# Two attention layers, a ternary feed-forward and a routed mixture of experts

A Trainium2 kernel in raw Bass, and a series of changes to it. Each change is traced through the code, then its result is given.

The kernel runs four batches of 512 tokens through `layers` and then passes all 2048 tokens through `experts`. In `layers` each engine has its own program: the tensor engine multiplies into eight PSUM banks, the scalar engine copies high parts and takes exponentials, the vector engine forms low parts, residuals and norms, and Pool computes reciprocal deviations and further low parts. Inside its `nc.Block()`, nothing but semaphores with absolute counts orders the engines, for example `xt_hi` and `xt_lo` for the two parts of the transposed activations `xt`. Near the end of `layers` the sync engine loads the weights of the first two expert steps into `wstage`, which lies over the first 3072 columns of `big`. The scalar engine and Pool split the first step into `w_first`, which lies after `wstage` in `big`.

## The inputs

The reference program's inputs, by name, type and shape:

~~~text
L0_attn_x: float32 [4, 512, 256]
L0_attn_Wq: float32 [256, 256]
L0_attn_Wk: float32 [256, 256]
L0_attn_Wv: float32 [256, 256]
L0_attn_Wo: float32 [256, 256]
L0_ffn_W_up: float32 [1024, 256]
L0_ffn_W_gate: float32 [1024, 256]
L0_ffn_W_down: float32 [256, 1024]
L1_attn_w_qkv: float32 [768, 256]
L1_attn_b_qkv: float32 [768]
L1_attn_w_out: float32 [256, 256]
L1_attn_b_out: float32 [256]
L1_ffn_gate_w: float32 [16, 256]
L1_ffn_gate_b: float32 [16]
L1_ffn_w1_shared: float32 [256, 176]
L1_ffn_w2_shared: float32 [176, 256]
L1_ffn_w3_shared: float32 [256, 176]
L1_ffn_w1_routed: float32 [16, 256, 176]
L1_ffn_w2_routed: float32 [16, 176, 256]
L1_ffn_w3_routed: float32 [16, 256, 176]
~~~

## The kernel

This version passes the check below. Parts that the changes do not touch are left out, as marked.

~~~python
from contextlib import ExitStack
import concourse.bass as bass
from concourse import mybir
ALU = mybir.AluOpType
ACT = mybir.ActivationFunctionType
F32 = mybir.dt.float32
F32R = mybir.dt.float32r
BF16 = mybir.dt.bfloat16
X = mybir.AxisListType.X
P = 128
D = 256
KH = D // P
B, T = 4, 512
TJ = T // P
NTOK = B * T
NH, HD = 16, 16
NP = NH // 2
HS = 64
Q_LO, K_LO, AUX = 16, 32, 48
FF = 1024
FM = FF // P
NE, EH = 16, 176
HID = NE * EH
TOP_K = 4
PAIR = 2 * P
NPAIRS = 1 + HID // PAIR
GROUP = 16
NEG = -1.0e30
EPS = 1e-5
TEPS = 1e-8
LOGIT_PAD = 20
XT_Z, XT_LN1, XT_LN2, XT_LN3 = range(4)
NXT = 4
XT_BANK = {XT_Z: 2, XT_LN1: 2, XT_LN2: 0, XT_LN3: 4}
XT0_BANK = 0
QK1_ORDER = (2, 3, 0, 1)
V_BANK = 2
WO_BANK = (4, 5, 0, 1)
HALF = T // 2
ROUTER_PARTS = 7
ROUTER_PAIR = 1
LN0_AGGR = 3
LAG = 2
T_BANK, PO_BANK = 6, 7
LOGIT_BANK = PO_BANK
TURN_AT = ((0, 0), (1, 1), (2, 1), (3, 1))
# ... lines 47 to 70 left out
ORDER = attention_order()
UNITS = [x for x in ORDER if x[0] in ("score", "scoreT")]
TURNS = [x for x in ORDER if x[0].startswith("turn")]
TURN_READS = {"turn_k": 2, "turn_q": 1, "turn_shifted_q": 1, "turn_out": 1}
N_TURN_READS = sum(TURN_READS[k] for k, _, _ in TURNS)
TERNARY_AT = ((4, 0), (5, 3), (7, 3))
ABS_AT = (("scoreT", 0, 0), ("scoreT", 1, 0), ("scoreT", 3, 0))
NORM3_AT = ORDER[0]
LOGITS_AT = ("turn_q", 0, 0)
TURN_LOGITS_AT = ("score", 0, 1)
Z_AT = ("value", NP - 1, TJ - 2)
assert NORM3_AT[0] == "turn_k"
N_ROUTE = 8 + 2 * TJ
# ... lines 84 to 86 left out
def unit_slot(unit):
    return UNITS.index(unit) % 3
def load_expert_step(sp, wstage, u, slot, w1, w3, w2, done):
    ats = [w1[:, bass.ts(u, PAIR)], w3[:, bass.ts(u, PAIR)], w2[bass.ts(u, PAIR), :]]
    for k in range(3):
        sp.dma_start(wstage[:, slot, k], ats[k].rearrange("(c p) n -> p c n", p=P)).then_inc(done, 16)
class Shared:
    pass
def router(dve, r, logits, b, part):
    at = b * N_ROUTE
    s = r.score[:, :, 0:NE]
# ... lines 98 to 130 left out
def routing_rows(routing_d, b):
    return routing_d[:, bass.ts(b, T)].rearrange("(e g) n -> e g n", e=NE)
def routing_copies(probt):
    return probt[:].rearrange("e (g n) -> e g n", g=1).to_broadcast([NE, EH // GROUP, T])
def layers(nc, x, wqkv0, wo0, w_up, w_gate, w_down, wqkv1, bqk1, bv1, wo1, bo1, gate_w, gate_b,
           w1, w3, w2, x3_d, routing_d, stage, below, absout, xt4, big, wstage, w_first, kept, r, ps):
    with ExitStack() as ctx:
        def sb(name, shape, dt=F32):
            return ctx.enter_context(nc.sbuf_tensor(name, shape, dt))
        def sem(name):
            return ctx.enter_context(nc.semaphore(name))
        wq0 = sb("wq0", [P, 2, KH, 3 * D], F32R)
        wo0s = sb("wo0s", [P, 2, KH, D], F32R)
        wq1 = sb("wq1", [P, 2, KH, 3 * D], F32R)
        wo1s = sb("wo1s", [P, 2, KH, D], F32R)
        gws = sb("gws", [P, 2, KH, NE], F32R)
        tup = sb("tup", [P, KH, FF], F32R)
        tgate = sb("tgate", [P, KH, FF], F32R)
        tdown = sb("tdown", [P, FM, D], F32R)
        abssum = sb("abssum", [P, 3])
        abstot = sb("abstot", [P, 3])
        tscale = sb("tscale", [P, 3])
        thalf = sb("thalf", [P, 3])
        tnhalf = sb("tnhalf", [P, 3])
        tsgd = sb("tsgd", [P, 1])
        bqk = sb("bqk", [P, 4])
        bv = sb("bv", [P, 2])
        bo = sb("bo", [P, D])
        identb = sb("identb", [P, P], BF16)
        mask_q = sb("mask_q", [P, P], BF16)
        mask_k = sb("mask_k", [P, P], BF16)
        epsc = sb("epsc", [P, TJ])
        halfc = sb("halfc", [P, TJ])
        xin = sb("xin", [P, TJ, D])
        xres = sb("xres", [P, TJ, D])
        xn = sb("xn", [P, TJ, D])
        xt = sb("xt", [P, 2, KH, T], F32R)
# ... lines 168 to 199 left out
        p1 = pt[:, 0:2].rearrange("p a h t -> p (a h) t")
        def by_tokens(bank):
            return ps[:, bank].rearrange("p (k t) -> p k t", k=KH)
        w_loaded = [sem("w_loaded_even"), sem("w_loaded_odd")]
# ... lines 204 to 279 left out
        N_CONSTS = 13
        block = ctx.enter_context(nc.Block())
        loads = [wqkv0, wo0, wqkv1, wo1, gate_w, w_up, w_gate, w_down]
        UP, DOWN = 5, 7
# ... lines 284 to 290 left out
        def _(sp):
            def load_weights(n):
                sp.dma_start(staged(n), loads[n].rearrange("(c p) n -> p c n", p=P)).then_inc(
                    w_loaded[n % 2], 16)
            sp.dma_start(xin[:], x[0:T, :].rearrange("(j p) n -> p j n", p=P)).then_inc(x_loaded, 16)
            load_weights(0)
            load_weights(1)
            sp.dma_start(bqk[:], bqk1).then_inc(bias_loaded, 16)
            sp.dma_start(bv[:], bv1).then_inc(bias_loaded, 16)
            sp.dma_start(bo[:], bo1.to_broadcast([P, D])).then_inc(bias_loaded, 16)
            sp.dma_start(gb[:], gate_b.to_broadcast([P, NE])).then_inc(bias_loaded, 16)
            sp.wait_ge(qkv0_split, 2)
            load_weights(2)
            for n in range(3, len(loads)):
                sp.wait_ge(split_end, n - 2)
                load_weights(n)
            def batch(b, more):
                x3_rows = x3_d[bass.ts(b, T), :].rearrange("(j p) n -> p j n", p=P)
                if more:
                    x_rows = x[bass.ts(b + 1, T), :].rearrange("(j p) n -> p j n", p=P)
                    sp.wait_ge(x1_ready, b * TJ + TJ)
                    sp.dma_start(xin[:], x_rows).then_inc(x_loaded, 16)
                else:
                    sp.wait_ge(s1_psum, TJ * B)
                    load_expert_step(sp, wstage, 0, 0, w1, w3, w2, first_loaded)
                    load_expert_step(sp, wstage, 1, 1, w1, w3, w2, second_loaded)
                sp.wait_ge(x3_ready, b * TJ + TJ)
                sp.dma_start(x3_rows, xres[:]).then_inc(x3_stored, 16)
            with sp.Fori(0, B - 1) as b:
                batch(b, True)
            batch(B - 1, False)
            sp.wait_ge(first_loaded, 48)
            sp.wait_ge(second_loaded, 48)
            sp.wait_ge(kept, 32 * B - 16)
            sp.wait_ge(x3_stored, 16 * B)
        @block.gpsimd
        def _(pool):
            def rstd_of(count, k):
                for g in range(2):
                    tiles = slice(2 * g, 2 * g + 2)
                    pool.wait_ge(aggr_done[k], TJ * count - 2 + 2 * g)
                    pool.tensor_tensor(vareps[:, k, tiles], mv[:, k, tiles, 1], epsc[:, tiles], ALU.add)\
                        .then_inc(vareps_done[k], 1)
                    pool.wait_ge(vareps_done[k], 2 * count - 1 + g)
                    pool.tensor_tensor(rstd[:, k, tiles], vareps[:, k, tiles], halfc[:, tiles], ALU.pow)\
                        .then_inc(rstd_done[k], 1)
            pool.memset(ident[:], 0.0).then_inc(const_zero, 1)
# ... lines 338 to 362 left out
            def prepare_weights():
# ... lines 364 to 369 left out
                for k in range(3):
                    pool.wait_ge(abs_summed, k + 1)
                    pool.partition_all_reduce(abstot[:, k:k + 1], abssum[:, k:k + 1], P,
                                              bass.bass_isa.ReduceOp.add).then_inc(scale_step, 1)
                    pool.wait_ge(scale_step, 4 * k + 1)
                    pool.tensor_scalar(tscale[:, k:k + 1], abstot[:, k:k + 1], 1.0 / (FF * D), TEPS,
# ... lines 376 to 391 left out
            def rest(b, more):
                rstd_of(b * 3 + 1, 1)
                for m in range(FM):
                    pool.wait_ge(hid_done, b * FM + m + 1)
                    pool.wait_ge(h_hi, b * FM + m + 1)
                    pool.tensor_tensor(hs[:, 1, m], hid[:, m % 2], hs[:, 0, m].bitcast(F32), ALU.subtract)\
                        .then_inc(h_lo, 1)
                    if m == LN0_AGGR and more:
                        rstd_of(b + 2, 0)
                rstd_of(b * 3 + 2, 1)
                pool.wait_ge(xn_ready[1], b * 12 + 2 * TJ)
                pool.tensor_tensor(xres[:], xres[:], bo[:].rearrange("p (a n) -> p a n", a=1).to_broadcast([P, TJ, D]),
                                   ALU.add).then_inc(bias_added, 1)
                if more:
                    pool.wait_ge(ctx_psum, b * 2 + 2)
                    pool.tensor_tensor(pfence[:], epsc[:, 0:1], epsc[:, 0:1], ALU.add)
                    pads()
                rstd_of(b * 3 + 3, 1)
# ... lines 410 to 414 left out
            rest(B - 1, False)
            pool.wait_ge(first_hi, 1)
            pool.tensor_tensor(w_first[0][:, 1], wstage[:, 0, 0:2], w_first[0][:, 0].bitcast(F32), ALU.subtract)\
                .then_inc(first_lo, 1)
            pool.wait_ge(first_hi, 2)
            pool.tensor_tensor(w_first[1][:, 1], wstage[:, 0, 2], w_first[1][:, 0].bitcast(F32), ALU.subtract)\
                .then_inc(first_lo, 1)
        @block.vector
        def _(dve):
# ... lines 424 to 441 left out
            def low_half(b, t, kh):
                dve.wait_ge(xt_hi, b * 2 * NXT + 2 * t + kh + 1)
                dve.tensor_tensor(xt[:, 1, kh], ps[:, XT_BANK[t] + kh], xt[:, 0, kh].bitcast(F32), ALU.subtract)\
                    .then_inc(xt_lo, 1)
            def low_tokens(b, t, g):
                at = slice(HALF * g, HALF * (g + 1))
                dve.wait_ge(xt_hi, b * 2 * NXT + 2 * t + g + 1)
                dve.tensor_tensor(xt[:, 1, :, at], by_tokens(XT_BANK[t] + g), xt[:, 0, :, at].bitcast(F32),
                                  ALU.subtract).then_inc(xt_lo, 1)
            def low_halves0(b):
                for g in range(2):
# ... lines 453 to 515 left out
            def feed_forward(b, more):
                for m in range(FM):
                    r = m % 2
                    dve.wait_ge(up_psum, b * 2 * FM + 2 * m + 2)
                    dve.wait_ge(silu_done, b * FM + m + 1)
                    if m >= 2:
                        dve.wait_ge(h_lo, b * FM + m - 1)
                    dve.tensor_tensor(hid[:, r], ps[:, 2 * r + 1], gated[:, r], ALU.mult).then_inc(hid_done, 1)
                    if more and m == LN0_AGGR - 1:
                        dve.wait_ge(x_loaded, b * 16 + 32)
                        for j in range(TJ):
                            statistics(0, j, xin)
                    elif more and m == LN0_AGGR:
                        aggregate(b + 2, 0, (0, 1, 2, 3))
                    elif more and m == LN0_AGGR + 2:
                        normalised(b + 2, 0, xin)
                if more:
                    low_halves0(b + 1)
                for j in range(TJ):
                    dve.wait_ge(down_psum, b * TJ + j + 1)
                    if j == 0:
                        dve.wait_ge(ternary, 1)
                    dve.scalar_tensor_tensor(xres[:, j], ps[:, 4 + j, 0:D], tsgd[:, 0:1], xres[:, j],
                                             ALU.mult, ALU.add).then_inc(x2_ready, 1)
                    if j:
                        tile_statistics(b, 2, j - 1, x2_ready)
# ... lines 542 to 592 left out
            def rest(b, more):
                tile_statistics(b, 1, TJ - 1, x1_ready)
                normalised(b * 3 + 1, 1, xres)
                for g in range(2):
                    low_tokens(b, XT_LN1, g)
                feed_forward(b, more)
                tile_statistics(b, 2, TJ - 1, x2_ready)
                normalised(b * 3 + 2, 1, xres)
                for g in range(2):
                    low_tokens(b, XT_LN2, g)
                second_attention(b)
                tile_statistics(b, 3, TJ - 1, x3_ready)
                if more:
                    low_heads(b + 1, 0)
                normalised(b * 3 + 3, 1, xres)
                if more:
                    for j in range(1, TJ):
                        low_heads(b + 1, j)
                else:
                    low_norm3(b)
# ... lines 613 to 630 left out
        def _(act):
# ... lines 632 to 634 left out
            def high_tokens(b, t, g):
                at = slice(HALF * g, HALF * (g + 1))
                act.wait_ge(xt_psum, b * 2 * NXT + 2 * t + g + 1)
                act.activation(xt[:, 0, :, at], by_tokens(XT_BANK[t] + g), ACT.Copy).then_inc(xt_hi, 1)
            def high_halves0(b):
                for g in range(2):
                    at = slice(HALF * g, HALF * (g + 1))
                    act.wait_ge(xt0_psum, b * 2 + g + 1)
                    act.activation(xt0[:, 0, :, at], by_tokens(XT0_BANK + g), ACT.Copy).then_inc(xt0_hi, 1)
            def high_heads(b):
                for j in range(TJ):
                    act.wait_ge(qk_psum, b * TJ + j + 1)
                    bank = ps[:, j].rearrange("p (h a c) -> p h a c", h=2 * NH, a=1)
                    act.activation(qkt[:, j, 0:NH, 0:AUX].rearrange("p h (a c) -> p h a c", c=HD)[:, :, 0:3:2],
                                   bank[:, 0:NH].to_broadcast([P, NH, 2, HD]), ACT.Copy).then_inc(qk_hi, 1)
                    act.activation(qkt[:, j, NH:2 * NH, 0:AUX].rearrange("p h (a c) -> p h a c", c=HD)[:, :, 0:2],
                                   bank[:, NH:2 * NH].to_broadcast([P, NH, 2, HD]), ACT.Copy).then_inc(qk_hi, 1)
            def copy_values0(b):
                for g in range(2):
                    act.wait_ge(v_psum, b * 2 + g + 1)
                    act.activation(vh[:, 2 * g:2 * g + 2, :, 0:HD],
                                   ps[:, V_BANK + g].rearrange("p (j h c) -> p j h c", j=2, h=NH),
                                   ACT.Copy).then_inc(v_ready, 1)
            def keep_routing(b):
                act.wait_ge(probt_psum, b + 1)
                act.activation(probt[:], ps[0:NE, PO_BANK], ACT.Copy).then_inc(probt_ready, 1)
                act.wait_ge(probt_ready, b + 1)
                act.dma_start(routing_rows(routing_d, b), routing_copies(probt)).then_inc(kept, 16)
            def attention(b, first):
                if not first:
                    high_norm3(b - 1)
                for event in ORDER:
                    kind, p, u = event
                    if kind in ("turn_k", "turn_q", "turn_shifted_q"):
                        if kind == "turn_k":
                            to = ka[0:P // 2, p % 4]
                            if p >= 4:
                                act.wait_ge(scored_t, b * 32 + TJ * (p - 3))
                        elif kind == "turn_q":
                            to = q1[:, p % 2]
                            if p >= 2:
                                act.wait_ge(scored, b * 32 + TJ * (p - 1))
                        else:
                            to = q2[:, p % 2]
                            if p >= 2:
                                act.wait_ge(scored_t, b * 32 + TJ * (p - 1))
                        act.wait_ge(turned, b * len(TURNS) + TURNS.index(event) + 1)
                        rows = P // 2 if kind == "turn_k" else P
                        act.activation(to, ps[0:rows, T_BANK], ACT.Copy).then_inc(turn_read, 1)
                    elif kind == "scoreT":
                        n = TJ * p + u
                        s = unit_slot(event)
                        w = T - P * u
                        act.wait_ge(scored_t, b * 32 + n + 1)
                        if n >= 3:
                            act.wait_ge(pv_done, b * 32 + n - 2)
                        act.activation(pt[:, n % 3, :, 0:w], ps[:, 2 * s:2 * s + 2, 0:w], ACT.Exp,
                                       scale=0.25).then_inc(exp_done, 1)
                    elif kind == "copy_out":
                        act.wait_ge(pv_done, b * 32 + 8 * (p + 1))
                        if p >= 2:
                            act.wait_ge(turned, b * len(TURNS) + TURNS.index(("turn_out", p - 2, 0)) + 1)
                        act.activation(ot[:, p % 2], ps[:, PO_BANK], ACT.Copy).then_inc(out_copied, 1)
                    if first and event in ABS_AT:
                        k = ABS_AT.index(event)
                        loaded(act, UP + k)
                        act.activation(absout[:], stage[:, (UP + k) % 2, :], ACT.Abs,
                                       accum_out=abssum[:, k:k + 1]).then_inc(abs_summed, 1)
                    if event == LOGITS_AT and not first:
                        keep_norm3(b - 1)
                    if event == Z_AT:
                        if not first:
                            act.wait_ge(kept, b * 32 - 16)
                        high_half(b, XT_Z, 0)
                high_half(b, XT_Z, 1)
                if not first:
                    keep_routing(b - 1)
            def feed_forward(b):
                def high(m):
                    act.wait_ge(hid_done, b * FM + m + 1)
                    act.activation(hs[:, 0, m], hid[:, m % 2], ACT.Copy).then_inc(h_hi, 1)
                for m in range(FM):
                    r = m % 2
                    act.wait_ge(up_psum, b * 2 * FM + 2 * m + 1)
                    if m >= 2:
                        act.wait_ge(hid_done, b * FM + m - 1)
                    act.activation(gated[:, r], ps[:, 2 * r], ACT.Silu, scale=tscale[:, 0:1]).then_inc(silu_done, 1)
                    if m:
                        high(m - 1)
                high(FM - 1)
            def second_attention(b):
                for n, m in enumerate(QK1_ORDER):
                    act.wait_ge(qk1_psum, b * 4 + n + 1)
                    act.activation(qk1[:, 0, m], ps[:, m], ACT.Identity, bias=bqk[:, m:m + 1]).then_inc(qk1_hi, 1)
                def high_values(j):
                    act.wait_ge(v1_psum, b * TJ + j + 1)
                    act.activation(v1[:, 0, j], ps[:, 4 + j, 0:D], ACT.Copy).then_inc(v1_hi, 1)
                high_values(0)
                high_values(1)
                for j in range(TJ):
                    if j >= 2:
                        high_values(j)
                    act.wait_ge(nm1_ready, b * TJ + j + 1)
                    act.activation(p1[:, j], ps[:, j], ACT.Exp, bias=nm1s[:, j:j + 1], scale=1.0 / 16,
                                   accum_out=rs1[:, j:j + 1]).then_inc(exp1_done, 1)
                for g in range(2):
                    act.wait_ge(pt1_psum, b * TJ + 2 * g + 2)
                    for c in range(2):
                        act.activation(ptr[:, 0, 2 * c:2 * c + 2, HALF * g:HALF * (g + 1)], by_tokens(4 + 2 * g + c),
                                       ACT.Copy).then_inc(pt1_hi, 1)
                for g in range(2):
                    act.wait_ge(ctx_psum, b * 2 + g + 1)
                    for kh in range(KH):
                        act.activation(xt[:, 0, kh, HALF * g:HALF * (g + 1)], by_tokens(g)[:, kh], ACT.Identity,
                                       bias=bv[:, kh:kh + 1]).then_inc(ctx_hi, 1)
            def split_first():
                act.wait_ge(first_loaded, 48)
                act.activation(w_first[0][:, 0], wstage[:, 0, 0:2], ACT.Copy).then_inc(first_hi, 1)
                act.activation(w_first[1][:, 0], wstage[:, 0, 2], ACT.Copy).then_inc(first_hi, 1)
            def rest(b, more):
                for g in range(2):
                    high_tokens(b, XT_LN1, g)
                feed_forward(b)
                if more:
                    high_halves0(b + 1)
                    copy_values0(b + 1)
                for g in range(2):
                    high_tokens(b, XT_LN2, g)
                second_attention(b)
                if more:
                    high_heads(b + 1)
                else:
                    split_first()
                    high_norm3(b)
                    keep_norm3(b)
            def high_norm3(b):
                for g in range(2):
                    high_tokens(b, XT_LN3, g)
            def keep_norm3(b):
                act.wait_ge(xt_lo, b * 2 * NXT + 2 * NXT)
                act.dma_start(xt4[:, bass.ts(b, 2 * KH)].bitcast(F32),
                              xt[:].rearrange("p l k t -> p (l k) t").bitcast(F32))\
                    .then_inc(kept, 16)
                act.wait_ge(logits_psum, b + 1)
                act.activation(elog[0:NE], ps[0:NE, LOGIT_BANK], ACT.Exp, scale=-1.0).then_inc(elog_done, 1)
            loaded(act, 0)
            act.activation(wq0[:, 0], staged(0), ACT.Copy).then_inc(qkv0_split, 1)
            high_halves0(0)
            copy_values0(0)
            high_heads(0)
            attention(0, True)
            act.wait_ge(bias_loaded, 64)
            with act.Fori(0, B - 1) as b:
                rest(b, True)
                attention(b + 1, False)
            rest(B - 1, False)
        @block.tensor
        def _(pe):
            def turn_half(bank, kh, src):
                for j in range(TJ):
                    mm = pe.transpose(ps[:, bank + kh, P * j:P * (j + 1)], src[:, j, P * kh:P * (kh + 1)], ident[:])
                mm.then_inc(xt_psum, 1)
            def turn_norm(bank, done, ready, count):
                for j in range(TJ):
                    pe.wait_ge(ready, count + j + 1)
                    for kh in range(KH):
                        mm = pe.transpose(by_tokens(bank + j // 2)[:, kh, P * (j % 2):P * (j % 2 + 1)],
                                          xn[:, j, P * kh:P * (kh + 1)], ident[:])
                    if j % 2:
                        mm.then_inc(done, 1)
            def halves_ready(b, t):
                for kh in range(KH):
                    pe.wait_ge(xt_lo, b * 2 * NXT + 2 * t + kh + 1)
            def product(out, left, right, start=True, stop=True):
                terms = [(l, r, kh) for kh in range(KH) for l, r in ((0, 0), (1, 0), (0, 1))]
# ... lines 810 to 826 left out
            def project(b):
                for j in range(TJ):
                    product(ps[:, j], tokens0(j), lambda part, kh: wq0[:, part, kh, 0:2 * D]).then_inc(qk_psum, 1)
            def turn_probs(b):
                pe.wait_ge(probs_ready, b + 1)
# ... lines 832 to 836 left out
            def attention(b, first):
# ... lines 838 to 841 left out
                for event in ORDER:
# ... lines 843 to 859 left out
                    elif kind in ("score", "scoreT"):
                        n = UNITS.index(event)
                        s = unit_slot(event)
                        if n >= 3:
                            before, bp, bu = UNITS[n - 3]
                            pe.wait_ge(max_done if before == "score" else exp_done, b * 32 + TJ * bp + bu + 1)
                        if event == UNITS[0]:
                            pe.wait_ge(v_ready, b * 2 + 2)
# ... lines 868 to 870 left out
                        for h, keys in enumerate((ka, kb)):
# ... lines 872 to 877 left out
                            else:
# ... lines 879 to 881 left out
                                mm = pe.matmul(ps[:, 2 * s + h, 0:P], identb[:], mask_k[:],
                                               start=False, stop=True)
                        mm.then_inc(scored if kind == "score" else scored_t, 1)
                    elif kind == "value":
                        n = TJ * p + u
# ... lines 887 to 905 left out
                    turn_probs(b - 1)
                pe.wait_ge(turn_read, b * N_TURN_READS + N_TURN_READS)
                turn_half(XT_BANK[XT_Z], 1, xn)
                pe.wait_ge(split_end, 1)
                for kh in range(KH):
                    pe.wait_ge(xt_lo, b * 2 * NXT + 2 * XT_Z + kh + 1)
                    for j in range(TJ):
                        for l, r in ((0, 0), (1, 0), (0, 1)):
                            mm = pe.matmul(ps[:, WO_BANK[j], 0:D], x_tile(j)(l, kh), wo0s[:, r, kh],
                                           start=kh == 0 and l == 0 and r == 0, stop=kh == 1 and r == 1)
                        if kh == 1:
                            mm.then_inc(attn_psum, 1)
                if not first:
                    pe.wait_ge(probt_ready, b)
            def feed_forward(b, more):
                pe.wait_ge(split_end, 7)
                pe.wait_ge(x1_ready, b * TJ + TJ)
                def down(m):
                    pe.wait_ge(h_lo, b * FM + m + 1)
                    for j in range(TJ):
                        for part in range(2):
                            mm = pe.matmul(ps[:, 4 + j, 0:D], hs[:, part, m, P * j:P * (j + 1)], tdown[:, m],
                                           start=m == 0 and part == 0, stop=m == FM - 1 and part == 1)
                        if m == FM - 1:
                            mm.then_inc(down_psum, 1)
                for m in range(FM + 2):
                    if m == FM and more:
                        pe.wait_ge(hid_done, b * FM + FM - 1)
                        turn_norm0(b + 1)
                    if m < FM:
                        r = m % 2
                        if m >= 2:
                            pe.wait_ge(hid_done, b * FM + m - 1)
                        for g, at in enumerate((slice(0, HALF), slice(HALF, T)) if m == 0 else (slice(0, T),)):
                            if m == 0:
                                pe.wait_ge(xt_lo, b * 2 * NXT + 2 * XT_LN1 + g + 1)
                            for w, bank in ((tup, 2 * r), (tgate, 2 * r + 1)):
                                for kh in range(KH):
                                    for part in range(2):
                                        mm = pe.matmul(ps[:, bank, at], w[:, kh, P * m:P * (m + 1)],
                                                       xt[:, part, kh, at],
                                                       start=kh == 0 and part == 0, stop=kh == 1 and part == 1)
                                if m or g:
                                    mm.then_inc(up_psum, 1)
                    if m >= 2:
                        down(m - 2)
            def second_attention(b, more):
                pe.wait_ge(split_end, 2)
                if more:
                    pe.wait_ge(v_ready, b * 2 + 4)
                for g in range(2):
                    at = slice(HALF * g, HALF * (g + 1))
                    pe.wait_ge(xt_lo, b * 2 * NXT + 2 * XT_LN2 + g + 1)
                    for m in (2, 3):
                        mm = product(ps[:, m, at], lambda part, kh: wq1[:, part, kh, P * m:P * (m + 1)],
                                     lambda part, kh: xt[:, part, kh, at])
                        if g:
                            mm.then_inc(qk1_psum, 1)
                for m in (0, 1):
                    product(ps[:, m], lambda part, kh: wq1[:, part, kh, P * m:P * (m + 1)],
                            lambda part, kh: xt[:, part, kh]).then_inc(qk1_psum, 1)
                def values(j):
                    product(ps[:, 4 + j, 0:D], x_tile(j), lambda part, kh: wq1[:, part, kh, 2 * D:3 * D])\
# ... lines 969 to 972 left out
                for j in range(TJ):
                    product(ps[:, j], lambda part, kh: qk1[:, part, kh, P * j:P * (j + 1)],
                            lambda part, kh: qk1[:, part, 2 + kh]).then_inc(s1_psum, 1)
                values(2)
                values(3)
# ... lines 978 to 985 left out
                for g in range(2):
                    pe.wait_ge(pt1_lo, b * TJ + 2 * g + 2)
                    for hh in range(KH):
# ... lines 989 to 993 left out
                        if hh == KH - 1:
                            mm.then_inc(ctx_psum, 1)
                pe.wait_ge(split_end, 3)
                for j in range(TJ):
                    if j % 2 == 0:
                        pe.wait_ge(ctx_lo, b * 4 + j + 2)
                    product(ps[:, 4 + j, 0:D], x_tile(j), lambda part, kh: wo1s[:, part, kh]).then_inc(out1_psum, 1)
            def make_logits(b):
                halves_ready(b, XT_LN3)
# ... lines 1003 to 1010 left out
            def rest(b, more):
                turn_norm(XT_BANK[XT_LN1], xt_psum, xn_ready[1], b * 12 + 0)
                feed_forward(b, more)
                if more:
                    values0(b + 1)
                turn_norm(XT_BANK[XT_LN2], xt_psum, xn_ready[1], b * 12 + 4)
                second_attention(b, more)
                if more:
                    project(b + 1)
                else:
                    turn_norm3(b)
                    make_logits(b)
                    turn_logits(b)
# ... lines 1024 to 1035 left out
def experts(nc, w1, w3, w2, x3_d, routing_d, xt4, wstage, w_first, kept, rt, ps, out):
    with ExitStack() as ctx:
        def sb(name, shape, dt=F32):
            return ctx.enter_context(nc.sbuf_tensor(name, shape, dt))
        def sem(name):
            return ctx.enter_context(nc.semaphore(name))
# ... lines 1042 to 1073 left out
        SUM_BANKS = ((6, 7), (2, 5))
        NU = 2 * B
        LOOPS = (NPAIRS - 2) // 2
# ... lines 1077 to 1083 left out
        def _(sp):
            def load_routing(u, slot):
                for s in range(2):
                    at = (2 * u + s - 2) * (P // GROUP)
                    rows = routing_d[bass.ds(at, P // GROUP), :].rearrange("(g a) n -> g a n", a=1)
                    sp.dma_start(routing[:, slot, s], rows.to_broadcast([P // GROUP, GROUP, NTOK]))\
                        .then_inc(routing_loaded[slot], 16)
            def load(u, slot):
                sp.wait_ge(y_ready, NU * (u - 1))
                load_expert_step(sp, wstage, u, slot, w1, w3, w2, w_loaded[slot])
                load_routing(u, slot)
            sp.wait_ge(kept, 32 * B)
            load_routing(1, 1)
            sp.dma_start(x3[:], x3_d.rearrange("(j p) n -> p j n", p=P)).then_inc(x3_loaded, 16)
            with sp.Fori(1, LOOPS + 1) as k:
                load(2 * k, 0)
                load(2 * k + 1, 1)
            for c in range(B):
                sp.wait_ge(summed, c + 1)
                sp.dma_start(out[bass.ts(c, T), :].rearrange("(j p) n -> p j n", p=P),
                             x3[:, TJ * c:TJ * (c + 1)]).then_inc(stored, 16)
            sp.wait_ge(stored, 16 * B)
        @block.gpsimd
        def _(pool):
            def split_low(u, slot):
                pool.wait_ge(w_hi, 2 * u)
                pool.tensor_tensor(w13s[slot][:, 1], wstage[:, slot, 0:2], w13s[slot][:, 0].bitcast(F32),
                                   ALU.subtract).then_inc(w_lo, 1)
                pool.tensor_tensor(w2s[slot][:, 1], wstage[:, slot, 2], w2s[slot][:, 0].bitcast(F32), ALU.subtract)\
                    .then_inc(w_lo, 1)
            def step(u, slot):
                for n in range(NU):
                    pool.wait_ge(y_hi, NU * u + n + 1)
                    pool.tensor_tensor(ys[:, n % 4, 1], y[:, n % 2], ys[:, n % 4, 0].bitcast(F32), ALU.subtract)\
                        .then_inc(y_lo, 1)
                    if n == 3 and not (isinstance(u, int) and u == NPAIRS - 1):
                        split_low(u + 1, 1 - slot)
            pool.memset(acc[:, :, bass.ts(B - 1, T)], 0.0).then_inc(acc_zeroed, 1)
            steps(pool, step)
        @block.scalar
        def _(act):
            def split(slot, round_):
                if round_ is not None:
                    act.wait_ge(w_loaded[slot], 48 * round_)
                act.activation(w13s[slot][:, 0], wstage[:, slot, 0:2], ACT.Copy).then_inc(w_hi, 1)
                act.activation(w2s[slot][:, 0], wstage[:, slot, 2], ACT.Copy).then_inc(w_hi, 1)
            def step(u, slot, next_round, shared=False, last=False):
                for n in range(NU):
                    r = n % 2
                    act.wait_ge(up_psum, NU * u + n + 1)
                    if shared:
                        if n >= 2:
                            act.wait_ge(y_ready, n - 1)
                        act.activation(h1[:, r], ps[:, 3 * r], ACT.Silu).then_inc(h1_copied, 1)
                    else:
                        act.activation(h1[:, r], ps[:, 3 * r], ACT.Copy).then_inc(h1_copied, 1)
                        act.wait_ge(gate_done, NU * (u - 1) + n + 1)
                        act.activation(act_h[:, r], gate[:, r], ACT.Silu).then_inc(silu_done, 1)
                    act.wait_ge(y_ready, NU * u + n + 1)
                    if shared and n == 3:
                        act.wait_ge(rt.probt_psum, B)
                        act.activation(rt.probt[:], turned_probs, ACT.Copy).then_inc(rt.probt_ready, 1)
                        act.wait_ge(rt.probt_ready, B)
                        act.dma_start(routing_rows(routing_d, B - 1), routing_copies(rt.probt)).then_inc(kept, 16)
                    if not (shared and n < 4):
                        act.wait_ge(y_used, NU * u + n - 3)
                    act.activation(ys[:, n % 4, 0], y[:, r], ACT.Copy).then_inc(y_hi, 1)
                    if n == 3 and not last:
                        if not shared:
                            act.wait_ge(y_used, NU * u)
                        split(1 - slot, next_round)
            step(0, 0, None, shared=True)
            with act.Fori(0, LOOPS) as k:
                step(2 * k + 1, 1, k + 1)
                step(2 * k + 2, 0, k + 1)
            step(NPAIRS - 1, 1, None, last=True)
        @block.vector
        def _(dve):
            def accumulate(c, chunk):
                for half, full in enumerate(((half_psum, c + 1), (y_used, 2 * c + 2))):
# ... lines 1164 to 1168 left out
                    else:
                        dve.tensor_tensor(total, sums, total, ALU.add).then_inc(acc_done, 1)
            def step(u, slot, routed_round):
                shared = isinstance(u, int) and u == 0
                for n in range(NU):
# ... lines 1174 to 1182 left out
                    else:
                        dve.tensor_tensor(gate[:, r], ps[:, 3 * r + 1], h1[:, r], ALU.mult).then_inc(gate_done, 1)
                        if n == 0:
                            dve.wait_ge(routing_loaded[slot], 32 * routed_round)
                        dve.wait_ge(y_lo, NU * u + n - 1)
                        dve.wait_ge(silu_done, NU * (u - 1) + n + 1)
# ... lines 1189 to 1212 left out
        def _(pe):
            def up(u, slot, n):
                r, c, s = n % 2, n // 2, n % 2
                shared = isinstance(u, int) and u == 0
# ... lines 1217 to 1221 left out
                for k in range(2):
                    terms = [(l, q, kh) for kh in range(KH) for l, q in ((0, 0), (1, 0), (0, 1))]
                    for i, (l, q, kh) in enumerate(terms):
                        mm = pe.matmul(ps[:, 3 * r + k], w13s[slot][:, l, k, kh, P * s:P * (s + 1)],
                                       xt4[:, 2 * KH * c + KH * q + kh], start=i == 0, stop=i == len(terms) - 1)
                mm.then_inc(up_psum, 1)
            def down(u, slot, n):
                c, s = n // 2, n % 2
                shared = isinstance(u, int) and u == 0
                if s == 0 and not (shared and c < 2):
                    pe.wait_ge(acc_done, 2 * (B * u + c - 1))
                pe.wait_ge(y_lo, NU * u + n + 1)
                if shared and n == 0:
                    pe.wait_ge(rt.route, (B - 1) * N_ROUTE + 1)
                if shared and n == 2:
                    pe.wait_ge(rt.probt_ready, B)
                for half in range(KH):
                    for l, q in ((0, 0), (1, 0), (0, 1)):
                        mm = pe.matmul(ps[:, SUM_BANKS[c % 2][half]], w2s[slot][:, l, s, P * half:P * (half + 1)],
                                       ys[:, n % 4, q],
                                       start=s == 0 and l == 0 and q == 0, stop=s == 1 and q == 1)
                    if s == 1 and half == 0:
                        mm.then_inc(half_psum, 1)
                mm.then_inc(y_used, 1)
            def step(u, slot):
                shared = isinstance(u, int) and u == 0
                for n in range(NU):
                    up(u, slot, n)
                    if shared and n == 3:
                        pe.wait_ge(rt.probs_ready, B)
                        for j in range(TJ):
                            mm = pe.transpose(turned_probs[:, P * j:P * (j + 1)], rt.probs[:, j], rt.ident[:])
                        mm.then_inc(rt.probt_psum, 1)
                    if n >= 2:
                        down(u, slot, n - 2)
# ... lines 1257 to 1263 left out
                if c == 0:
                    pe.wait_ge(y_ready, NU * NPAIRS)
                if c >= 2:
                    pe.wait_ge(summed, c - 1)
                for j in range(TJ):
                    for half in range(KH):
                        at = D * (j % 2) + P * half
                        first = T * c + P * j
                        mm = pe.transpose(ps[:, 3 * (c % 2) + j // 2, at:at + P], acc[:, half, first:first + P],
                                          rt.ident[:])
                mm.then_inc(acc_turned, 1)
def program(nc, t, out):
    x3_d = nc.dram_tensor("x3_kept", [NTOK, D], F32).ap()
    routing_d = nc.dram_tensor("routing_kept", [HID // GROUP, NTOK], F32).ap()
    with ExitStack() as ctx:
        with nc.sbuf_tensor("stage", [P, 2, 2048], F32) as stage, \
                nc.sbuf_tensor("below", [P, 2, 2048], BF16) as below, \
                nc.sbuf_tensor("absout", [P, 2048], BF16) as absout:
            pass
        xt4 = ctx.enter_context(nc.sbuf_tensor("xt4", [P, B * 2 * KH, T], F32R))
        with nc.sbuf_tensor("wstage", [P, 2, 3, 2, PAIR], F32) as wstage:
            pass
        big = ctx.enter_context(nc.sbuf_tensor("big", [P, 8192], F32R))
        at = 2 * 3 * 2 * PAIR
        w_first = (big[:, at:at + 4 * 2 * PAIR].rearrange("p (l k c n) -> p l k c n", l=2, k=2, c=2),
                   big[:, at + 4 * 2 * PAIR:at + 6 * 2 * PAIR].rearrange("p (l c n) -> p l c n", l=2, c=2))
        ps = ctx.enter_context(nc.psum_tensor("ps", [P, 8, 512], F32))
        r = Shared()
        def sb(name, shape):
            return ctx.enter_context(nc.sbuf_tensor(name, shape, F32))
        r.elog = sb("elog", [P, T])
        r.sigmoid = sb("sigmoid", [P, TJ, NE])
# ... lines 1296 to 1307 left out
        r.route = ctx.enter_context(nc.semaphore("route"))
        r.probs_ready = ctx.enter_context(nc.semaphore("probs_ready"))
        r.logits_turned = ctx.enter_context(nc.semaphore("logits_turned"))
        r.probt_psum = ctx.enter_context(nc.semaphore("probt_psum"))
        r.probt_ready = ctx.enter_context(nc.semaphore("probt_ready"))
        kept = ctx.enter_context(nc.semaphore("kept"))
# ... lines 1314 to 1317 left out
def kernel(**inputs):
# ... lines 1319 to 1349 left out
    t = {k: nc.dram_tensor(k + "_in", v.shape, F32, kind="ExternalInput").ap() for k, v in arrays.items()}
    out = nc.dram_tensor("out", [NTOK, D], F32, kind="ExternalOutput").ap()
# ... lines 1352 to 1355 left out
~~~

## The check

Each version is built for the chip and then run in the instruction-level simulator with its race detector on. The run must end, and the outputs must be finite and agree with the reference within bounds. A version can fail by a data race (a PSUM bank conflict among them), a semaphore race, a deadlock, NaN or inf, wrong values, a read of memory that it has not written, or a refusal by the build. The simulator fills memory that was never written with NaN and refuses most reads of bytes that still belong to an earlier tile.

## Change 1, to the kernel above

This one passes the check and is taken as given; some later changes start from it.

~~~diff
--- before.py
+++ after.py
@@ -772,8 +772,7 @@
                     high_tokens(b, XT_LN3, g)
             def keep_norm3(b):
                 act.wait_ge(xt_lo, b * 2 * NXT + 2 * NXT)
-                act.dma_start(xt4[:, bass.ts(b, 2 * KH)].bitcast(F32),
-                              xt[:].rearrange("p l k t -> p (l k) t").bitcast(F32))\
+                act.dma_start(xt4[:, bass.ts(b, 2 * KH)].bitcast(F32), xt[:].rearrange("p l k t -> p (l k) t").bitcast(F32))\
                     .then_inc(kept, 16)
                 act.wait_ge(logits_psum, b + 1)
                 act.activation(elog[0:NE], ps[0:NE, LOGIT_BANK], ACT.Exp, scale=-1.0).then_inc(elog_done, 1)
~~~

## Change 2, on top of change 1

~~~diff
--- before.py
+++ after.py
@@ -149,6 +149,7 @@
         tdown = sb("tdown", [P, FM, D], F32R)
         abssum = sb("abssum", [P, 3])
         abstot = sb("abstot", [P, 3])
+        meaneps = sb("meaneps", [P, 3])
         tscale = sb("tscale", [P, 3])
         thalf = sb("thalf", [P, 3])
         tnhalf = sb("tnhalf", [P, 3])
@@ -917,8 +918,8 @@
                 if not first:
                     pe.wait_ge(probt_ready, b)
             def feed_forward(b, more):
+                halves_ready(b, XT_LN1)
                 pe.wait_ge(split_end, 7)
-                pe.wait_ge(x1_ready, b * TJ + TJ)
                 def down(m):
                     pe.wait_ge(h_lo, b * FM + m + 1)
                     for j in range(TJ):
@@ -935,17 +936,12 @@
                         r = m % 2
                         if m >= 2:
                             pe.wait_ge(hid_done, b * FM + m - 1)
-                        for g, at in enumerate((slice(0, HALF), slice(HALF, T)) if m == 0 else (slice(0, T),)):
-                            if m == 0:
-                                pe.wait_ge(xt_lo, b * 2 * NXT + 2 * XT_LN1 + g + 1)
-                            for w, bank in ((tup, 2 * r), (tgate, 2 * r + 1)):
-                                for kh in range(KH):
-                                    for part in range(2):
-                                        mm = pe.matmul(ps[:, bank, at], w[:, kh, P * m:P * (m + 1)],
-                                                       xt[:, part, kh, at],
-                                                       start=kh == 0 and part == 0, stop=kh == 1 and part == 1)
-                                if m or g:
-                                    mm.then_inc(up_psum, 1)
+                        for w, bank in ((tup, 2 * r), (tgate, 2 * r + 1)):
+                            for kh in range(KH):
+                                for part in range(2):
+                                    mm = pe.matmul(ps[:, bank], w[:, kh, P * m:P * (m + 1)], xt[:, part, kh],
+                                                   start=kh == 0 and part == 0, stop=kh == 1 and part == 1)
+                            mm.then_inc(up_psum, 1)
                     if m >= 2:
                         down(m - 2)
             def second_attention(b, more):
@@ -1236,8 +1232,7 @@
                     pe.wait_ge(rt.probt_ready, B)
                 for half in range(KH):
                     for l, q in ((0, 0), (1, 0), (0, 1)):
-                        mm = pe.matmul(ps[:, SUM_BANKS[c % 2][half]], w2s[slot][:, l, s, P * half:P * (half + 1)],
-                                       ys[:, n % 4, q],
+                        mm = pe.matmul(ps[:, SUM_BANKS[c % 2][half]], w2s[slot][:, l, s, P * half:P * (half + 1)], ys[:, n % 4, q],
                                        start=s == 0 and l == 0 and q == 0, stop=s == 1 and q == 1)
                     if s == 1 and half == 0:
                         mm.then_inc(half_psum, 1)
@@ -1275,8 +1270,7 @@
     x3_d = nc.dram_tensor("x3_kept", [NTOK, D], F32).ap()
     routing_d = nc.dram_tensor("routing_kept", [HID // GROUP, NTOK], F32).ap()
     with ExitStack() as ctx:
-        with nc.sbuf_tensor("stage", [P, 2, 2048], F32) as stage, \
-                nc.sbuf_tensor("below", [P, 2, 2048], BF16) as below, \
+        with nc.sbuf_tensor("stage", [P, 2, 2048], F32) as stage, nc.sbuf_tensor("below", [P, 2, 2048], BF16) as below, \
                 nc.sbuf_tensor("absout", [P, 2048], BF16) as absout:
             pass
         xt4 = ctx.enter_context(nc.sbuf_tensor("xt4", [P, B * 2 * KH, T], F32R))
~~~

In the tensor engine's `feed_forward`, `halves_ready(b, XT_LN1)` replaces the `x1_ready` wait and the per-half `xt_lo` waits, `m == 0` runs at full width, an unused `meaneps` is allocated, and lines are rejoined. Two things are to be checked: whether `xt_lo` at that count implies that the reads of the `WO_BANK` banks behind `x1_ready` are over, and whether `up_psum` still rises by two per `m`.

`WO_BANK = (4, 5, 0, 1)`, and the up products at `m == 0` write banks 0 and 1. `halves_ready(b, XT_LN1)` waits for `xt_lo` at 8b+3 and 8b+4 before any of them. Those counts come from `low_tokens(b, XT_LN1, g)`, which the vector engine's strict FIFO queue holds behind `tile_statistics(b, 1, TJ - 1, x1_ready)` and `normalised(b * 3 + 1, 1, xres)`. They also need `xt_hi`, hence `xt_psum`, hence `turn_norm` over four `xn` tiles made from residual rows already summed. So 8b+4 lies behind the four bank reads, and behind the reads of banks 2 and 3 that `m == 1` overwrites. `turn_norm` is issued before `feed_forward`, so the wait closes no circle.

The loop `for w, bank` has two passes, each ending in `mm.then_inc(up_psum, 1)`. That gives two per `m` and 16 per batch, matching the waits at `2 * m + 1` and `2 * m + 2`. The replaced code counted only `g == 1` at `m == 0`, also two. A full-width output is 512 fp32, exactly one bank, with one `start` per group.

Verdict: it passes the check.

Result: the version passed the check.

## Change 3, to the kernel above

~~~diff
--- before.py
+++ after.py
@@ -310,15 +310,14 @@
                     x_rows = x[bass.ts(b + 1, T), :].rearrange("(j p) n -> p j n", p=P)
                     sp.wait_ge(x1_ready, b * TJ + TJ)
                     sp.dma_start(xin[:], x_rows).then_inc(x_loaded, 16)
-                else:
-                    sp.wait_ge(s1_psum, TJ * B)
-                    load_expert_step(sp, wstage, 0, 0, w1, w3, w2, first_loaded)
-                    load_expert_step(sp, wstage, 1, 1, w1, w3, w2, second_loaded)
                 sp.wait_ge(x3_ready, b * TJ + TJ)
                 sp.dma_start(x3_rows, xres[:]).then_inc(x3_stored, 16)
             with sp.Fori(0, B - 1) as b:
                 batch(b, True)
             batch(B - 1, False)
+            sp.wait_ge(ctx_psum, 2 * B)
+            load_expert_step(sp, wstage, 0, 0, w1, w3, w2, first_loaded)
+            load_expert_step(sp, wstage, 1, 1, w1, w3, w2, second_loaded)
             sp.wait_ge(first_loaded, 48)
             sp.wait_ge(second_loaded, 48)
             sp.wait_ge(kept, 32 * B - 16)
~~~

The change moves both `load_expert_step` calls in `layers` from the last `batch` to after it, behind a wait on `ctx_psum` instead of `s1_psum`. Two things are to be checked: whether every access to the bytes of `big` under `wstage` is over when the loads start, and whether `x3_ready` reaches its last count without anything that follows the `first_loaded` wait in `split_first`.

`wstage` holds 2 x 3 x 2 x 256 = 3072 floats per partition, the first 3072 of the 8192 in `big`. In the kernel above, `s1_psum` at `TJ * B` = 16 is what frees those bytes. The tensor engine's `second_attention` issues the products that end in `s1_psum` before the loop that ends in `ctx_psum`, and the Trainium skill's TensorE page says that matmuls complete in program order. `ctx_psum` at 8, two per batch, therefore includes `s1_psum` at 16, so all that the old wait ordered stays ordered.

The sync engine now needs `x3_ready` at 16 before it loads. In the last batch the scalar engine runs `second_attention(b)`, with every `qk1_hi`, `v1_hi`, `exp1_done`, `pt1_hi` and `ctx_hi`, before `split_first()`. Pool's `bias_added` precedes its `first_hi` waits, and the `out1_psum` products precede `turn_norm3(b)`. The vector engine reaches `tile_statistics(b, 3, TJ - 1, x3_ready)` before `low_norm3(b)`. The count thus completes while the scalar engine stands at `first_loaded`, and three loads of 16 then release it.

Verdict: it passes the check.

Result: the version passed the check.

## Change 4, on top of change 1

~~~diff
--- before.py
+++ after.py
@@ -149,6 +149,7 @@
         tdown = sb("tdown", [P, FM, D], F32R)
         abssum = sb("abssum", [P, 3])
         abstot = sb("abstot", [P, 3])
+        meaneps = sb("meaneps", [P, 3])
         tscale = sb("tscale", [P, 3])
         thalf = sb("thalf", [P, 3])
         tnhalf = sb("tnhalf", [P, 3])
@@ -787,6 +788,9 @@
                 rest(b, True)
                 attention(b + 1, False)
             rest(B - 1, False)
+            act.wait_ge(first_loaded, 48)
+            act.activation(w_first[0][:, 0], wstage[:, 0, 0:2], ACT.Copy).then_inc(first_hi, 1)
+            act.activation(w_first[1][:, 0], wstage[:, 0, 2], ACT.Copy).then_inc(first_hi, 1)
         @block.tensor
         def _(pe):
             def turn_half(bank, kh, src):
@@ -1236,8 +1240,7 @@
                     pe.wait_ge(rt.probt_ready, B)
                 for half in range(KH):
                     for l, q in ((0, 0), (1, 0), (0, 1)):
-                        mm = pe.matmul(ps[:, SUM_BANKS[c % 2][half]], w2s[slot][:, l, s, P * half:P * (half + 1)],
-                                       ys[:, n % 4, q],
+                        mm = pe.matmul(ps[:, SUM_BANKS[c % 2][half]], w2s[slot][:, l, s, P * half:P * (half + 1)], ys[:, n % 4, q],
                                        start=s == 0 and l == 0 and q == 0, stop=s == 1 and q == 1)
                     if s == 1 and half == 0:
                         mm.then_inc(half_psum, 1)
@@ -1275,8 +1278,7 @@
     x3_d = nc.dram_tensor("x3_kept", [NTOK, D], F32).ap()
     routing_d = nc.dram_tensor("routing_kept", [HID // GROUP, NTOK], F32).ap()
     with ExitStack() as ctx:
-        with nc.sbuf_tensor("stage", [P, 2, 2048], F32) as stage, \
-                nc.sbuf_tensor("below", [P, 2, 2048], BF16) as below, \
+        with nc.sbuf_tensor("stage", [P, 2, 2048], F32) as stage, nc.sbuf_tensor("below", [P, 2, 2048], BF16) as below, \
                 nc.sbuf_tensor("absout", [P, 2048], BF16) as absout:
             pass
         xt4 = ctx.enter_context(nc.sbuf_tensor("xt4", [P, B * 2 * KH, T], F32R))
~~~

The change appends to the scalar engine's program in `layers` a `first_loaded` wait and two copies into `w_first` that increment `first_hi`, keeps `split_first`, allocates an unused `meaneps`, and rejoins lines. Two things are to be checked: whether the appended writes of `w_first` are ordered against the Pool subtracts that read the same bytes, and whether `first_hi` at 1 and 2 still marks finished high parts.

In the last batch `split_first` writes `w_first[0][:, 0]` and raises `first_hi` to 1. Pool, after `rest(B - 1, False)`, waits for that and subtracts, reading `w_first[0][:, 0]`, then raises `first_lo`. The appended copy writes the same `w_first[0][:, 0]`. Its wait, `first_loaded` at 48, was already met in `split_first`. Between the two copies the scalar engine waits for `xt_psum`, `xt_lo` and `logits_psum`. The last Pool work that these reach back to is the third norm's `rstd_of(b * 3 + 3, 1)`, which stands before the subtract in Pool's program. Nothing there waits on `first_lo`, so the write is unordered against the read: a data race. The copy into `w_first[1][:, 0]` has the same fault but comes second.

`first_hi` now climbs to 4, yet Pool waits only for 1 and 2, which `split_first` supplies first, so those counts still mark finished parts. The repeated copy stores the same bits from an unchanged `wstage` slot, so the bytes end as they were; the rule on unordered accesses is still broken.

Verdict: it fails with a data race.

Result: the version failed with a data race.

~~~text
RaceCondition: Single-core race (core 0)
WRITE(big) without proper synchronization with prior op READ(big) which is Pool instruction #168, but this WRITE is only synchronized with Pool instructions through #167.
Prior Instruction I-391 :  PL TensorTensor wait:S[first_hi]>=1 out=[dt.float32r@big_set+4096:[[8192, 128], [1, 1024]]] in=[dt.float32@wstage_set:[[3072, 128], [1, 1024]], dt.float32@big_set+3072:[[8192, 128], [1, 1024]]] op=AluOpType.subtract  update:S[first_lo]++1
Current Instruction I-2247 : ACT Activation wait:S[first_loaded]>=48 out=[dt.float32r@big_set+3072:[[8192, 128], [1, 1024]]] in=[dt.float32@wstage_set:[[3072, 128], [1, 1024]], 0, 1, 0] func=ActivationFunctionType.Copy  update:S[first_hi]++1
~~~
